# A change to a kernel

A Trainium2 kernel in Tile for eight cores. Each change is traced through the code before it is run; then its result is given, and at the end why.

## The inputs

From the reference program:

~~~python
kernel_name = 'mk_flamingo_gated_d2_seqx_r8_b66513'
~~~

The reference program's inputs, by name, type and shape, before any split over the cores:

~~~text
x: bfloat16 [4, 256, 512]
ctx_4096: bfloat16 [4, 64, 512]
g_xattn: bfloat16 [2]
g_ffn: bfloat16 [2]
L0_xattn_Wq: bfloat16 [512, 4096]
L0_xattn_bq: bfloat16 [4096]
L0_xattn_Wkv: bfloat16 [512, 2048]
L0_xattn_bkv: bfloat16 [2048]
L0_xattn_Wo: bfloat16 [4096, 512]
L0_xattn_bo: bfloat16 [512]
L0_ffn_w_gate_up: bfloat16 [2752, 512]
L0_ffn_w_down: bfloat16 [512, 1376]
L1_xattn_Wq: bfloat16 [512, 4096]
L1_xattn_Wk: bfloat16 [512, 1024]
L1_xattn_Wv: bfloat16 [512, 1024]
L1_xattn_Wo: bfloat16 [4096, 512]
L1_xattn_q_norm_w: bfloat16 [128]
L1_xattn_k_norm_w: bfloat16 [128]
L1_ffn_base_W: bfloat16 [512, 512]
L1_ffn_gate_W: bfloat16 [28, 512]
L1_ffn_lora_A: bfloat16 [28, 8, 512]
L1_ffn_lora_B: bfloat16 [28, 512, 8]
~~~

## The kernel

This version passes the check below.

~~~python
import math
from contextlib import ExitStack
from concourse import bass, mybir
from concourse.libnrt import (
    PhysicalAddress,
    get_dma_mask_from_physical,
    logical_to_physical_core_id,
)
from concourse.masks import make_identity
F32 = mybir.dt.float32
BF = mybir.dt.bfloat16
AF = mybir.ActivationFunctionType
OP = mybir.AluOpType
AX = mybir.AxisListType
PAIRS = ("core_a", "core_b")
ISQ = 128.0 ** -0.5
def input_shard_spec():
    return {
        "x": (PAIRS, None, None),
        "ctx_4096": (PAIRS, None, None),
        "L0_xattn_Wq": (None, "hbm"),
        "L0_xattn_bq": ("hbm",),
        "L0_xattn_Wo": ("hbm", None),
        "L1_xattn_Wq": (None, "hbm"),
        "L1_xattn_Wk": (None, "hbm"),
        "L1_xattn_Wv": (None, "hbm"),
        "L1_xattn_Wo": ("hbm", None),
    }
def _target(arm, rank):
    chip = arm.logical - arm.logical % 8
    dst = logical_to_physical_core_id(
        (chip + rank) % 128, arm.node_id_4, trn_type="TRN2"
    )
    mask = get_dma_mask_from_physical(arm.pa.phys, dst)
    return PhysicalAddress.from_phys(dst), mask
def kernel(tc, ins, outs):
    nc = tc.nc
    out = outs[0][:]
    ins = {k: v[:] for k, v in ins.items()}
    pid = nc.partition_id()
    par = pid % 2
    POOL = mybir.EngineType.Pool
    ET = mybir.EngineType
    with ExitStack() as es:
        cp = es.enter_context(tc.tile_pool(name="const", bufs=1))
        wp = es.enter_context(tc.tile_pool(name="wts", bufs=1))
        ap = es.enter_context(tc.tile_pool(name="acts", bufs=1))
        tp = es.enter_context(tc.tile_pool(name="tmp", bufs=3))
        pt = es.enter_context(
            tc.tile_pool(name="pt", bufs=1, space=bass.MemoryType.PSUM)
        )
        pa = es.enter_context(
            tc.tile_pool(name="pa", bufs=1, space=bass.MemoryType.PSUM)
        )
        ps_scope = ExitStack()
        ps = ps_scope.enter_context(
            tc.tile_pool(name="ps", bufs=4, space=bass.MemoryType.PSUM)
        )
        es.enter_context(tc.manual_schedule(engines={ET.PE, ET.Activation, ET.DVE, ET.Pool, ET.SP}))
        dve, act, pool, pe = nc.vector, nc.scalar, nc.gpsimd, nc.tensor
        def psum():
            return ps.tile([128, 512], F32, tag="s", name="ps_s")
        turn = {"t": 0, "a": 0}
        def bank(pool_, kind, which, shape, dt):
            if which is None:
                which = turn[kind]
                turn[kind] ^= 1
            return pool_.tile(shape, dt, tag=f"{kind}{which}", name=f"ps_{kind}{which}")
        def pst(n=1024, which=None, dt=BF):
            return bank(pt, "t", which, [128, n], dt)
        def acc(which=None):
            return bank(pa, "a", which, [128, 512], F32)
        def copy(eng, dst, src):
            return eng.copy(dst, src) if eng is act else eng.tensor_copy(dst, src)
        ld, ld2, ld3 = nc.sync.dma_start, nc.scalar.dma_start, nc.gpsimd.dma_start
        x_own = ap.tile([128, 512], BF, name="x_own")
        x_oth = ap.tile([128, 512], BF, name="x_oth")
        ctx = ap.tile([128, 512], BF, name="ctx")
        xin = ins["x"]
        ld2(out=x_oth[:], in_=xin[0, bass.ds(128 - par * 128, 128), :])
        act.preload_act_table_set("natural_log_exp_and_others")
        ld(out=x_own[:], in_=xin[0, bass.ds(par * 128, 128), :])
        ld(out=ctx[0:64, :], in_=ins["ctx_4096"][0])
        ld(out=ctx[64:128, :], in_=ins["ctx_4096"][0])
        def kin(w):
            return w.rearrange("(k p) n -> p k n", p=128)
        wk0 = wp.tile([128, 4, 512], BF, tag="wC", name="wk0")
        wv0 = wp.tile([128, 4, 512], BF, tag="wD", name="wv0")
        wkv = kin(ins["L0_xattn_Wkv"])
        ld(out=wk0[:], in_=wkv[:, :, bass.ds(par * 512, 512)])
        ld(out=wv0[:], in_=wkv[:, :, bass.ds(par * 512 + 1024, 512)])
        rows = cp.tile([32, 128], BF, name="rows")
        rows2 = cp.tile([32, 128], BF, name="rows2")
        dve.memset(rows[:], 0.0)
        dve.memset(rows2[:], 0.0)
        wq0 = wp.tile([128, 4, 2048], BF, tag="wA", name="wq0")
        wq0_d = kin(ins["L0_xattn_Wq"])
        for c in range(4):
            ld(out=wq0[:, :, c * 512:(c + 1) * 512], in_=wq0_d[:, :, c * 512:(c + 1) * 512])
        wo0 = wp.tile([128, 16, 512], BF, tag="wB", name="wo0")
        wo0_d = kin(ins["L0_xattn_Wo"])
        for c in range(4):
            ld(out=wo0[:, c * 4:c * 4 + 4, :], in_=wo0_d[:, c * 4:c * 4 + 4, :])
        wg = wp.tile([128, 6, 512], BF, tag="wA2", name="wg")
        wu = wp.tile([128, 6, 512], BF, tag="wU", name="wu")
        gu_d = ins["L0_ffn_w_gate_up"]
        for w, o in ((wg, 0), (wu, 1376)):
            ld(out=w[:, 0:5, :], in_=gu_d[bass.ds(par * 688 + o, 640), :].rearrange("(c p) h -> p c h", p=128))
            ld(out=w[0:48, 5, :], in_=gu_d[bass.ds(par * 688 + (o + 640), 48), :])
        wdn = wp.tile([128, 4, 688], BF, name="wdn")
        ld(out=wdn[:], in_=ins["L0_ffn_w_down"][:, bass.ds(par * 688, 688)].rearrange("(c p) i -> p c i", p=128))
        wgT = [wp.tile([128, 4, 688], BF, name=f"wgT{i}") for i in range(2)]
        wuT = [wp.tile([128, 4, 688], BF, name=f"wuT{i}") for i in range(2)]
        wdT = [wp.tile([128, 6, 512], BF, name=f"wdT{i}") for i in range(2)]
        ident = cp.tile([128, 128], BF, name="ident")
        make_identity(nc, ident[:])
        eps5 = cp.tile([128, 1], F32, name="eps5")
        dve.memset(eps5[:], 1e-5)
        eps6 = cp.tile([128, 1], F32, name="eps6")
        dve.memset(eps6[:], 1e-6)
        lisq = cp.tile([128, 1], F32, name="lisq")
        dve.memset(lisq[:], -0.5 * math.log(128.0))
        ones = cp.tile([128, 1], BF, name="ones")
        dve.memset(ones[:], 1.0)
        ld3(out=rows[16:20, :], in_=ins["L0_xattn_bkv"].rearrange("(h d) -> h d", d=128)[bass.ds(par * 4, 4), :])
        ld3(out=rows[20:24, :], in_=ins["L0_xattn_bkv"].rearrange("(h d) -> h d", d=128)[bass.ds(par * 4 + 8, 4), :])
        ld3(out=rows[0:16, :], in_=ins["L0_xattn_bq"].rearrange("(h d) -> h d", d=128))
        gates = cp.tile([128, 4], BF, name="gates")
        ld3(out=gates[:, 0:2], in_=ins["g_xattn"][None, :].broadcast_to([128, 2]))
        ld3(out=gates[:, 2:4], in_=ins["g_ffn"][None, :].broadcast_to([128, 2]))
        bo = cp.tile([128, 512], BF, name="bo")
        ld3(out=bo[:], in_=ins["L0_xattn_bo"][None, :].broadcast_to([128, 512]))
        ld3(out=rows2[0:1, :], in_=ins["L1_xattn_q_norm_w"][None, :])
        ld3(out=rows2[1:2, :], in_=ins["L1_xattn_k_norm_w"][None, :])
        recv_a = ap.tile([128, 512], BF, name="recv_a")
        recv_x = ap.tile([128, 4, 128], BF, name="recv_x")
        recv_b = ap.tile([128, 512], BF, name="recv_b")
        recv_f = ap.tile([128, 8, 512], BF, name="recv_f")
        pool.memset(recv_f[:], 0.0)
        pool.memset(wdT[0][:, 5, :], 0.0)
        vz = ap.tile([128, 2, 512], BF, name="vz")
        pool.memset(vz[:], 0.0)
        wk1 = wp.tile([128, 4, 512], BF, tag="wC", name="wk1")
        wv1 = wp.tile([128, 4, 512], BF, tag="wD", name="wv1")
        wb = wp.tile([128, 4, 512], BF, name="wb")
        wq1 = wp.tile([128, 4, 2048], BF, tag="wB", name="wq1")
        wo1 = wp.tile([128, 16, 512], BF, tag="wA", name="wo1")
        la = wp.tile([112, 2, 512], BF, name="la")
        gw = wp.tile([28, 512], BF, name="gw")
        lbn = wp.tile([112, 128, 8], BF, tag="wU", name="lbn")
        lbp = wp.tile([112, 8, 128], BF, name="lbp")
        lb = wp.tile([112, 2, 512], BF, name="lb")
        def transpose4(dst, src, eng=dve):
            p = pst(512)
            for k in range(4):
                pe.transpose(p[:, k * 128:(k + 1) * 128], src[:, k * 128:(k + 1) * 128], ident[:])
            copy(eng, dst, p[:].rearrange("p (k t) -> p k t", k=4))
        def ln_stats(src, name):
            st = tp.tile([128, 6], F32, tag="bst", name="st_" + name)
            mv = tp.tile([128, 2], F32, tag="bmv", name="mv_" + name)
            rs = tp.tile([128, 1], F32, tag="brs", name="rs_" + name)
            dve.bn_stats(st[:], src)
            dve.bn_aggr(mv[:], st[:])
            act.activation(rs[:], mv[:, 1:2], AF.Ln, bias=eps5[:])
            act.activation(rs[:], rs[:], AF.Exp, scale=-0.5)
            return mv, rs
        def ln_apply(src, mv, rs, name):
            xl = tp.tile([128, 512], BF, tag="h", name="xl_" + name)
            dve.tensor_scalar(xl[:], src, mv[:, 0:1], rs[:], OP.subtract, OP.mult)
            return xl
        def layernorm(src, name):
            return ln_apply(src, *ln_stats(src, name), name)
        ctxT = ap.tile([128, 4, 128], BF, name="ctxT")
        xT = ap.tile([128, 4, 2, 128], BF, tag="xv", name="xT")
        s1 = ln_stats(x_oth[:], "x1")
        s0 = ln_stats(x_own[:], "x0")
        transpose4(ctxT[:], ctx)
        xl1 = ln_apply(x_oth[:], *s1, "x1")
        xl0 = ln_apply(x_own[:], *s0, "x0")
        transpose4(xT[:, :, 1, :], xl1)
        transpose4(xT[:, :, 0, :], xl0, act)
        bT_ps = pst(1024)
        pe.transpose(bT_ps[:, 0:32], rows[:], ident[0:32, 0:32])
        bT = cp.tile([128, 32], F32, name="bT")
        dve.tensor_copy(bT[:], bT_ps[:, 0:32])
        te = cp.tile([128, 4], F32, name="te")
        tg = cp.tile([128, 4], F32, name="tg")
        act.activation(te[:], gates[:], AF.Exp, scale=-2.0)
        dve.tensor_scalar(te[:], te[:], 1e30, 1.0, OP.min, OP.add)
        dve.reciprocal(te[:], te[:])
        dve.tensor_scalar(tg[:], te[:], 2.0, -1.0, OP.mult, OP.add)
        xb = ap.tile([128, 512], F32, name="xb")
        pool.tensor_scalar(xb[:], bo[:], tg[:, 0:1], None, OP.mult)
        pool.tensor_tensor(xb[:], xb[:], x_own[:], OP.add)
        kT0 = ap.tile([128, 4, 64], BF, name="kT0")
        vT0 = ap.tile([128, 4, 64], BF, name="vT0")
        for w, dst, bcol in ((wk0, kT0, 16), (wv0, vT0, 20)):
            p = acc()
            for h in range(4):
                for k in range(4):
                    pe.matmul(p[:, h * 64:(h + 1) * 64], w[:, k, h * 128:(h + 1) * 128],
                              ctxT[:, k, 0:64], start=k == 0, stop=k == 3)
            dve.tensor_tensor(
                dst[:], p[:, 0:256].rearrange("p (h t) -> p h t", h=4),
                bT[:, bcol:bcol + 4].unsqueeze(2).broadcast_to([128, 4, 64]), OP.add)
        qT0 = ap.tile([128, 16, 2, 128], BF, tag="q", name="qT0")
        vw = ap.tile([128, 8, 512], BF, tag="vo", name="vw")
        pT0 = ap.tile([128, 2, 8, 128], BF, tag="pk", name="pT0")
        def l0_q(t, eng):
            p = psum()
            for j in range(2):
                h = 2 * t + j
                for k in range(4):
                    pe.matmul(p[:, j * 256:(j + 1) * 256], wq0[:, k, h * 128:(h + 1) * 128],
                              xT[:, k, :, :], start=k == 0, stop=k == 3)
            for j in range(2):
                h = 2 * t + j
                src = p[:, j * 256:(j + 1) * 256].rearrange("p (b t) -> p b t", b=2)
                if eng is act:
                    act.activation(qT0[:, h, :, :], src, AF.Identity, bias=bT[:, h:h + 1])
                else:
                    dve.tensor_scalar(qT0[:, h, :, :], src, bT[:, h:h + 1], None, OP.add)
        def l0_vw(j, eng):
            p = psum()
            for i in range(2):
                pe.matmul(p[i * 64:(i + 1) * 64, :], vT0[:, j // 2, :], wo0[:, 2 * j + i, :], start=True, stop=True)
            copy(eng, vw[:, j, :], p[:])
        sc = {}
        def l0_s(blk, half):
            p = acc()
            for i in range(8):
                h = half * 8 + i
                pe.matmul(p[:, i * 64:(i + 1) * 64], qT0[:, h, blk, :], kT0[:, h // 4, :], start=True, stop=True)
            sc[blk, half] = p
        def l0_sa(blk, half):
            p3 = sc[blk, half][:].rearrange("p (h t) -> p h t", h=8)
            mx = tp.tile([128, 8], F32, tag="mx0", name="mx0")
            dve.tensor_reduce(mx[:], p3, AX.X, OP.max)
            sc[blk, half] = (p3, mx)
        def l0_se(blk, half):
            p3, mx = sc[blk, half]
            sb = tp.tile([128, 8, 64], F32, tag="f", name="sb0")
            dve.tensor_tensor(sb[:], p3, mx[:].unsqueeze(2).broadcast_to([128, 8, 64]), OP.subtract)
            e = tp.tile([128, 8, 64], BF, tag="e0", name="e0", bufs=2)
            act.activation(e[:], sb[:], AF.Exp, scale=ISQ)
            sc[blk, half] = e
        def l0_sb(blk, half):
            e = sc[blk, half]
            sm = tp.tile([128, 8], F32, tag="sm0", name="sm0")
            dve.tensor_reduce(sm[:], e[:], AX.X, OP.add)
            rc = tp.tile([128, 8], F32, tag="rc0", name="rc0")
            dve.reciprocal(rc[:], sm[:])
            pn = tp.tile([128, 8, 64], BF, tag="pn0", name="pn0", bufs=4)
            pool.tensor_tensor(pn[:], e[:], rc[:].unsqueeze(2).broadcast_to([128, 8, 64]), OP.mult)
            sc[blk, half] = pn
        def l0_sc(blk, half, eng):
            transpose4(pT0[:, blk, half * 4:half * 4 + 4, :], sc[blk, half][:].rearrange("p h t -> p (h t)"), eng)
        def l0_out(blk, last=True):
            p = acc()
            for j in range(8):
                pe.matmul(p[:], pT0[:, blk, j, :], vw[:, j, :], start=j == 0, stop=last and j == 7)
            return p
        for t, eng in enumerate((act, dve, act, dve)):
            l0_q(t, eng)
        l0_q(4, act)
        l0_s(1, 0)
        l0_s(0, 0)
        l0_sa(1, 0)
        l0_se(1, 0)
        l0_q(5, act)
        l0_sa(0, 0)
        l0_sb(1, 0)
        l0_q(6, act)
        l0_se(0, 0)
        l0_q(7, act)
        l0_sb(0, 0)
        with tc.collective(
            replica_groups=[list(range(8))],
            shared_outs=[recv_a[:], recv_x[:], recv_b[:], recv_f[:], wgT[1][:], wuT[1][:], wdT[1][:]],
            sems=7,
        ) as cc:
            def send_partner(dst, src, slot):
                for arm in tc.SwitchCoreId([POOL]):
                    pa_, mask = _target(arm, (arm.logical % 8) ^ 1)
                    cc.remote_dma(dst, src, remote_sem=cc.sems[slot], pid=pa_.pnc, routing_id=pa_.rid, dma_engine_mask=mask)
            def recv(dst, slot):
                cc.wait_inc(cc.sems[slot], 16, acquire=[dst])
            def warm(n):
                p = psum()
                for _ in range(n):
                    pe.matmul(p[:], ident[:], vw[:, 0, :], start=True, stop=True)
            def t_tile():
                return ps.tile([128, 1024], BF, tag="s", name="ps_tt")
            def gu_transpose(src, dst, c, eng):
                p = t_tile()
                for i, n in ((0, 128), (1, 128 if c < 4 else 48)):
                    for k in range(4):
                        pe.transpose(p[:, (i * 4 + k) * 128:(i * 4 + k) * 128 + n], src[0:n, c + i, k * 128:(k + 1) * 128], ident[0:n, 0:n])
                if c < 4:
                    copy(eng, dst[:, :, c * 128:(c + 2) * 128].rearrange("p k (i t) -> p k i t", t=128),
                         p[:].rearrange("p (i k t) -> p k i t", k=4, t=128))
                else:
                    copy(eng, dst[:, :, 512:640], p[:, 0:512].rearrange("p (k t) -> p k t", t=128))
                    copy(eng, dst[:, :, 640:688], p[:, 512:1024].rearrange("p (k t) -> p k t", t=128)[:, :, 0:48])
            def dn_transpose(c, eng):
                p = t_tile()
                for i, n in ((0, 128), (1, 128 if c < 4 else 48)):
                    for k in range(4):
                        o = (c + i) * 128
                        pe.transpose(p[0:n, (i * 4 + k) * 128:(i * 4 + k + 1) * 128], wdn[:, k, o:o + n], ident[:])
                if c < 4:
                    copy(eng, wdT[0][:, c:c + 2, :].rearrange("p c t -> p (c t)"), p[:])
                else:
                    copy(eng, wdT[0][:, 4, :], p[:, 0:512])
                    return copy(eng, wdT[0][0:48, 5, :], p[0:48, 512:1024])
            l0_vw(0, act)
            l0_vw(1, act)
            l0_s(1, 1)
            l0_s(0, 1)
            l0_vw(2, act)
            l0_sa(1, 1)
            l0_se(1, 1)
            l0_sc(1, 0, act)
            l0_vw(3, act)
            l0_sa(0, 1)
            l0_sb(1, 1)
            l0_vw(4, act)
            l0_vw(5, act)
            l0_se(0, 1)
            l0_sb(0, 1)
            gu_transpose(wg, wgT[0], 0, act)
            l0_vw(6, dve)
            l0_sc(1, 1, dve)
            l0_vw(7, act)
            gu_transpose(wg, wgT[0], 4, dve)
            gu_transpose(wg, wgT[0], 2, act)
            l0_sc(0, 0, dve)
            p1 = l0_out(1)
            snd_a = ap.tile([128, 512], BF, tag="snd", name="snd_a")
            act.copy(snd_a[:], p1[:])
            send_partner(recv_a[:], snd_a[:], 0)
            recv(recv_a[:], 0)
            send_partner(wgT[1][:], wgT[0][:], 4)
            recv(wgT[1][:], 4)
            l0_sc(0, 1, dve)
            p0 = l0_out(0, last=False)
            gu_transpose(wu, wuT[0], 0, act)
            pe.matmul(p0[:], ident[:], recv_a[:], start=False, stop=True)
            x2 = ap.tile([128, 512], F32, tag="r24", name="x2")
            dve.scalar_tensor_tensor(x2[:], p0[:], tg[:, 0:1], xb[:], OP.mult, OP.add)
            gu_transpose(wu, wuT[0], 2, act)
            s2 = ln_stats(x2[:], "x2")
            gu_transpose(wu, wuT[0], 4, dve)
            act.preload_act_table_set("silu_and_others")
            xl2 = ln_apply(x2[:], *s2, "x2")
            send_partner(wuT[1][:], wuT[0][:], 5)
            recv(wuT[1][:], 5)
            dn_transpose(0, act)
            dn_transpose(2, act)
            x2T = ap.tile([128, 4, 128], BF, tag="x24", name="x2T")
            transpose4(x2T[:], xl2)
            hT = ap.tile([128, 12, 128], BF, name="hT")
            def ffn0_g(half, c0, c1):
                pg, pu = psum(), psum()
                for w, p in ((wgT[half], pg), (wuT[half], pu)):
                    for c in range(c0, c1):
                        n = 128 if c < 5 else 48
                        for k in range(4):
                            pe.matmul(p[0:n, (c - c0) * 128:(c - c0 + 1) * 128], w[:, k, c * 128:c * 128 + n], x2T[:, k, :],
                                      start=k == 0, stop=k == 3)
                for a, b, n in ((c0, min(c1, 5), 128),) + (((5, 6, 48),) if c1 == 6 else ()):
                    sl = slice((a - c0) * 128, (b - c0) * 128)
                    sg = tp.tile([128, 512], F32, tag="f", name="sg")
                    act.activation(sg[0:n, sl], pg[0:n, sl], AF.Silu)
                    dve.tensor_tensor(hT[0:n, half * 6 + a:half * 6 + b, :].rearrange("p c t -> p (c t)"), sg[0:n, sl], pu[0:n, sl], OP.mult)
            wd_last = dn_transpose(4, dve)
            ffn0_g(0, 0, 3)
            send_partner(wdT[1][:], wdT[0][:], 6)
            recv(wdT[1][:], 6)
            for w, n in ((wk1, "L1_xattn_Wk"), (wv1, "L1_xattn_Wv")):
                for k in range(4):
                    w_ = ld(out=w[:, k, :], in_=kin(ins[n])[:, k, :])
                    if w is wk1 and k == 0:
                        tc.add_manual_dep(w_.ins, wd_last.ins.name,
                                          mybir.DependencyInfo(mybir.DependencyClass.Sync, mybir.DependencyReason.DATA),
                                          reason="the transposed FFN0 weights go first")
            for q in range(4):
                ld(out=lbn[q * 28:(q + 1) * 28, :, :], in_=ins["L1_ffn_lora_B"][:, q * 128:(q + 1) * 128, :])
            pool.tensor_copy(lbp[:], lbn[:].rearrange("e o r -> e r o"))
            for c in range(4):
                ld(out=wb[:, c, :], in_=ins["L1_ffn_base_W"].rearrange("(c p) d -> p c d", p=128)[:, c, :])
            wq1_d = kin(ins["L1_xattn_Wq"])
            for c in range(4):
                for k in range(4):
                    ld(out=wq1[:, k, c * 512:(c + 1) * 512], in_=wq1_d[:, k, c * 512:(c + 1) * 512])
            wo1_d = kin(ins["L1_xattn_Wo"])
            for c in range(16):
                ld(out=wo1[:, c, :], in_=wo1_d[:, c, :])
            for i in range(2):
                ld(out=la[:, i, :], in_=ins["L1_ffn_lora_A"].rearrange("e r d -> (e r) d")[i * 112:(i + 1) * 112, :])
            ld(out=gw[:], in_=ins["L1_ffn_gate_W"])
            for i in range(2):
                for q in range(4):
                    ld(out=lb[:, i, q * 128:(q + 1) * 128], in_=lbp[q * 28 + i * 14:q * 28 + i * 14 + 14, :, :])
            ffn0_g(0, 3, 6)
            ffn0_g(1, 0, 3)
            ffn0_g(1, 3, 6)
            act.preload_act_table_set("natural_log_exp_and_others")
            py = acc()
            for half in range(2):
                for c in range(6):
                    n = 128 if c < 5 else 48
                    pe.matmul(py[:], hT[0:n, half * 6 + c, :], wdT[half][0:n, c, :], start=half == 0 and c == 0, stop=half == 1 and c == 5)
            x3 = ap.tile([128, 512], F32, name="x3")
            dve.scalar_tensor_tensor(x3[:], py[:], tg[:, 2:3], x2[:], OP.mult, OP.add)
            b2 = pst(1024)
            pe.transpose(b2[:, 0:32], rows2[:], ident[0:32, 0:32])
            wqk = cp.tile([128, 1], F32, name="wqk")
            kT1 = ap.tile([128, 4, 384], BF, tag="pk", name="kT1")
            v1 = ap.tile([128, 2, 512], BF, tag="xv", name="v1")
            def kv_mm(srcT, which):
                pk, pv = psum(), psum()
                for p, w in ((pk, wk1), (pv, wv1)):
                    for k in range(4):
                        pe.matmul(p[:], srcT[:, k, :], w[:, k, :], start=k == 0, stop=k == 3)
                return pk, pv
            def kv_a(pkv, which):
                pk, pv = pkv
                ksq = tp.tile([128, 512], F32, tag="f", name="ksq")
                act.activation(ksq[:], pk[:], AF.Square)
                if which == 2:
                    act.copy(vz[0:64, 0, :], pv[0:64, :])
                    act.copy(vz[64:128, 1, :], pv[64:128, :])
                else:
                    act.copy(v1[:, which, :], pv[:])
                ss = tp.tile([128, 4], F32, tag="kss", name="kss")
                dve.tensor_reduce(ss[:], ksq[:].rearrange("p (h d) -> p h d", h=4), AX.X, OP.add)
                rk = tp.tile([128, 4], F32, tag="rk", name="rk")
                act.activation(rk[:], ss[:], AF.Ln, bias=eps6[:], scale=1.0 / 128)
                act.activation(rk[:], rk[:], AF.Exp, scale=-0.5)
                kn = tp.tile([128, 512], BF, tag="h", name="kn")
                dve.tensor_tensor(kn[:].rearrange("p (h d) -> p h d", h=4), pk[:].rearrange("p (h d) -> p h d", h=4),
                                  rk[:].unsqueeze(2).broadcast_to([128, 4, 128]), OP.mult)
                return kn
            def kv_b(kn, which):
                p = pst(512)
                for h in range(4):
                    pe.transpose(p[:, h * 128:(h + 1) * 128], kn[:, h * 128:(h + 1) * 128], ident[:])
                p3 = p[:].rearrange("p (h t) -> p h t", h=4)
                if which == 2:
                    dve.tensor_scalar(kT1[:, :, 0:64], p3[:, :, 0:64], wqk[:], None, OP.mult)
                    dve.tensor_scalar(kT1[:, :, 320:384], p3[:, :, 0:64], wqk[:], None, OP.mult)
                else:
                    o = 64 + which * 128
                    dve.tensor_scalar(kT1[:, :, o:o + 128], p3, wqk[:], None, OP.mult)
            wbT = wp.tile([128, 4, 4, 128], BF, name="wbT")
            laT = wp.tile([128, 4, 252], BF, name="laT")
            def wb_transpose(c, eng):
                p = t_tile()
                for i in range(2):
                    for k in range(4):
                        pe.transpose(p[:, (i * 4 + k) * 128:(i * 4 + k + 1) * 128], wb[:, c + i, k * 128:(k + 1) * 128], ident[:])
                copy(eng, wbT[:, :, c:c + 2, :].rearrange("p k i t -> p i k t"), p[:].rearrange("p (i k t) -> p i k t", i=2, k=4))
            def la_transpose(eng):
                p = pst(1024)
                for src, n, o in ((la[:, 0, :], 112, 0), (la[:, 1, :], 112, 112), (gw[:], 28, 224)):
                    for k in range(4):
                        pe.transpose(p[:, k * 252 + o:k * 252 + o + n], src[:, k * 128:(k + 1) * 128], ident[0:n, 0:n])
                act.activation(laT[:].rearrange("p k n -> p (k n)"), p[:, 0:1008], AF.Copy, scale=2.0)
            wb_transpose(0, act)
            pk = kv_mm(ctxT, 2)
            s3 = ln_stats(x3[:], "x3")
            xl3 = ln_apply(x3[:], *s3, "x3")
            x3T = ap.tile([128, 4, 128], BF, name="x3T")
            warm(2)
            transpose4(x3T[:], xl3)
            send_partner(recv_x[:], x3T[:], 1)
            b2s = cp.tile([128, 2], F32, name="b2s")
            dve.tensor_copy(b2s[:], b2[:, 0:2])
            dve.tensor_tensor(wqk[:], b2s[:, 0:1], b2s[:, 1:2], OP.mult)
            kn2 = kv_a(pk, 2)
            pk = kv_mm(x3T, 0)
            kn0 = kv_a(pk, 0)
            kv_b(kn2, 2)
            qT1 = ap.tile([128, 2, 16, 128], BF, tag="q", name="qT1")
            rq = ap.tile([128, 2, 16], F32, name="rq")
            sqs = {}
            def l1_q(blk, g, srcT, p=None):
                p = p or psum()
                for j in range(4):
                    h = g * 4 + j
                    for k in range(4):
                        pe.matmul(p[:, j * 128:(j + 1) * 128], wq1[:, k, h * 128:(h + 1) * 128], srcT[:, k, :],
                                  start=k == 0, stop=k == 3)
                dst = qT1[:, blk, g * 4:g * 4 + 4, :].rearrange("p h t -> p (h t)")
                copy((act, dve)[g % 2], dst, p[:])
                sq = tp.tile([128, 512], BF, tag="qsq", name="qsq", bufs=6)
                pool.tensor_tensor(sq[:], dst, dst, OP.mult)
                sqs[blk, g] = sq
            def l1_rq(blk, g0, g1, prs=None):
                prs = prs or pst(512, None, F32)
                for g in range(g0, g1):
                    for j in range(4):
                        o = (g - g0) * 4 + j
                        pe.matmul(prs[:, o:o + 1], sqs[blk, g][:, j * 128:(j + 1) * 128], ones[:], start=True, stop=True)
                r = rq[:, blk, g0 * 4:g1 * 4]
                act.activation(r, prs[:, 0:(g1 - g0) * 4], AF.Ln, bias=eps6[:], scale=1.0 / 128)
                act.activation(r, r, AF.Exp, bias=lisq[:], scale=-0.5)
            wb_transpose(2, act)
            l1_q(0, 0, x3T)
            l1_q(0, 1, x3T)
            kv_b(kn0, 0)
            recv(recv_x[:], 1)
            pk = kv_mm(recv_x, 1)
            kn1 = kv_a(pk, 1)
            l1_q(1, 0, recv_x)
            l1_q(1, 1, recv_x)
            kv_b(kn1, 1)
            oT1 = ap.tile([128, 2, 16, 128], BF, tag="vo", name="oT1")
            units = [(blk, g, jj) for blk in (1, 0) for g in range(4) for jj in range(2)]
            st = {}
            def at_a(u):
                blk, g, jj = units[u]
                h0 = g * 4 + jj * 2
                if u < 2:
                    p = [psum()[:, 0:320] for _ in range(2)]
                else:
                    p2 = ps2.tile([128, 2, 512], F32, tag="s2", name="ps_s2")
                    p = [p2[:, i, 0:320] for i in range(2)]
                m2 = tp.tile([128, 2], F32, tag="m2", name="m2")
                for i in range(2):
                    o = 64 if i == 0 else 0
                    pe.matmul(p[i], qT1[:, blk, h0 + i, :], kT1[:, g, o:o + 320], start=True, stop=True)
                if u < 2:
                    for i in range(2):
                        dve.tensor_reduce(m2[:, i:i + 1], p[i], AX.X, OP.max)
                else:
                    dve.tensor_reduce(m2[:], p2[:, :, 0:320], AX.X, OP.max)
                st[u] = [p, m2]
            def at_e(u):
                blk, g, jj = units[u]
                h0 = g * 4 + jj * 2
                p, m2 = st[u]
                pr = tp.tile([128, 2, 320], BF, tag="pr", name="pr", bufs=4)
                nb = tp.tile([128, 2], F32, tag="nb", name="nb")
                sm = tp.tile([128, 2], F32, tag="sm", name="sm")
                dve.scalar_tensor_tensor(nb[:], m2[:], -1.0, rq[:, blk, h0:h0 + 2], OP.mult, OP.mult)
                for i in range(2):
                    act.activation(pr[:, i, :], p[i], AF.Exp, bias=nb[:, i:i + 1],
                                   scale=rq[:, blk, h0 + i:h0 + i + 1], accum_out=sm[:, i:i + 1])
                st[u] = [pr, sm]
            def at_r(u):
                rc = tp.tile([128, 2], F32, tag="rc", name="rc")
                dve.reciprocal(rc[:], st[u][1][:])
                st[u].append(rc)
            def at_n(u):
                pr, _, rc = st[u]
                for i, eng in enumerate((pool if 1 < u < 14 else dve, dve)):
                    eng.tensor_scalar(pr[:, i, :], pr[:, i, :], rc[:, i:i + 1], None, OP.mult)
            def at_b(u):
                pr = st[u][0][:].rearrange("p i k -> p (i k)")
                p = pst(640, 0)
                for dcol, scol in ((0, 0), (128, 384), (256, 128), (384, 512), (512, 256)):
                    pe.transpose(p[:, dcol:dcol + 128], pr[:, scol:scol + 128], ident[:])
                pT = tp.tile([128, 640], BF, tag="pT", name="pT")
                dve.tensor_copy(pT[:], p[:, 0:640])
                st[u] = pT
            po = {}
            def at_c(u):
                blk, g, jj = units[u]
                pT = st.pop(u)
                if jj == 0:
                    po[blk, g] = acc(1) if g % 2 == 0 else pst(512, 1, F32)
                if u == n - 1:
                    po[blk, g] = acc(1)
                o = po[blk, g][:, jj * 256:(jj + 1) * 256]
                gs = slice(g * 128, (g + 1) * 128)
                pe.matmul(o, v1[:, 0, gs], pT[:, 0:256], start=True, stop=False, skip_group_check=True)
                pe.matmul(o, v1[:, 1, gs], pT[:, 256:512], start=False, stop=False, skip_group_check=True)
                for i in range(2):
                    pe.matmul(o[:, i * 128:(i + 1) * 128], vz[:, i, gs], pT[:, 512:640], start=False, stop=True,
                              skip_group_check=True)
                if u >= n - 2:
                    h0 = g * 4 + jj * 2
                    copy((act, dve)[jj], oT1[:, blk, h0:h0 + 2, :].rearrange("p h t -> p (h t)"), o)
                elif jj == 1:
                    act.copy(oT1[:, blk, g * 4:g * 4 + 4, :].rearrange("p h t -> p (h t)"), po[blk, g][:])
            outp = {}
            def at_d(u):
                blk, g, jj = units[u]
                if blk not in outp:
                    outp[blk] = acc(0)
                p = outp[blk]
                for h in range(g * 4 + jj * 2, g * 4 + jj * 2 + 2):
                    pe.matmul(p[:], oT1[:, blk, h, :], wo1[:, h, :], start=h == 0, stop=h == 15)
            snd_b = ap.tile([128, 512], BF, tag="snd", name="snd_b")
            n = len(units)
            l1_q(1, 2, recv_x, acc(0))
            l1_rq(1, 0, 1)
            at_a(0)
            at_e(0)
            at_a(1)
            at_e(1)
            l1_q(1, 3, recv_x, acc(1))
            l1_rq(1, 1, 2)
            at_r(0)
            at_n(0)
            l1_q(0, 2, x3T, acc(0))
            l1_q(0, 3, x3T, pst(512, 1, F32))
            ps_scope.close()
            ps2 = es.enter_context(tc.tile_pool(name="ps2", bufs=2, space=bass.MemoryType.PSUM))
            for u in range(n + 4):
                if u + 2 < n:
                    at_a(u + 2)
                if u + 1 < n:
                    at_r(u + 1)
                if u == 11:
                    act.copy(snd_b[:], outp[1][:])
                    send_partner(recv_b[:], snd_b[:], 2)
                    recv(recv_b[:], 2)
                if u + 2 < n:
                    at_e(u + 2)
                if u + 1 < n:
                    at_n(u + 1)
                for v in {10: (6, 7), 11: ()}.get(u, (u - 4,) if u >= 4 else ()):
                    if v == n - 2:
                        pe.matmul(outp[0][:], ident[:], recv_b[:], start=False, stop=False)
                    at_d(v)
                if 1 <= u <= n:
                    at_c(u - 1)
                if u < n:
                    at_b(u)
                if u == 0:
                    l1_rq(1, 2, 4, acc(0))
                if u == 2:
                    l1_rq(0, 0, 4, acc(0))
            q0 = outp[0]
            def warm4(n):
                p = acc()
                for _ in range(n):
                    pe.matmul(p[:], ident[:], wo1[:, 0, :], start=True, stop=True)
            x4 = ap.tile([128, 512], F32, tag="r24", name="x4")
            sx = tp.tile([128, 1], F32, tag="sx", name="sx")
            nmu = tp.tile([128, 1], F32, tag="nmu", name="nmu")
            dve.scalar_tensor_tensor(x4[:], q0[:], tg[:, 1:2], x3[:], OP.mult, OP.add, accum_out=sx[:])
            la_transpose(act)
            warm4(4)
            dve.tensor_scalar(nmu[:], sx[:], -1.0 / 512, None, OP.mult)
            xl4 = tp.tile([128, 512], BF, tag="h", name="xl4")
            dve.tensor_scalar(xl4[:], x4[:], nmu[:], None, OP.add)
            sv = tp.tile([128, 1], F32, tag="sv", name="sv")
            jk = tp.tile([128, 512], F32, tag="f", name="jk")
            act.activation(jk[:], x4[:], AF.Square, bias=nmu[:], accum_out=sv[:])
            rs4 = tp.tile([128, 1], F32, tag="rs4", name="rs4")
            act.activation(rs4[:], sv[:], AF.Ln, bias=eps5[:], scale=1.0 / 512)
            act.activation(rs4[:], rs4[:], AF.Exp, scale=-0.5)
            rh = tp.tile([128, 3], F32, tag="rh", name="rh")
            x4T = ap.tile([128, 4, 128], BF, tag="x24", name="x4T")
            transpose4(x4T[:], xl4)
            dve.tensor_scalar(rh[:, 0:1], rs4[:], 0.5, None, OP.mult)
            dve.tensor_scalar(rh[:, 1:2], rs4[:], -0.5, None, OP.mult)
            dve.tensor_scalar(rh[:, 2:3], rs4[:], tg[:, 3:4], None, OP.mult)
            warm4(2)
            pl, pf = acc(), pst(512, None, F32)
            for o, n in ((224, 28), (0, 224)):
                for k in range(4):
                    pe.matmul(pl[:, o:o + n], x4T[:, k, :], laT[:, k, o:o + n], start=k == 0, stop=k == 3)
            for k in range(4):
                pe.matmul(pf[:], x4T[:, k, :], wbT[:, k, :, :].rearrange("p c t -> p (c t)"), start=k == 0, stop=False)
            lg = pl[:, 224:252]
            m8 = tp.tile([128, 8], F32, tag="m8", name="m8")
            dve.max(m8[:], lg)
            nm = tp.tile([128, 1], F32, tag="nm", name="nm")
            dve.tensor_scalar(nm[:], m8[:, 0:1], rh[:, 1:2], None, OP.mult)
            ex = tp.tile([128, 28], F32, tag="ex", name="ex")
            act.activation(ex[:], lg, AF.Exp, bias=nm[:], scale=rh[:, 0:1])
            gm = tp.tile([128, 28], F32, tag="gm", name="gm")
            gs_ = tp.tile([128, 1], F32, tag="gs", name="gs")
            dve.scalar_tensor_tensor(gm[:], lg, m8[:, 1:2], ex[:], OP.is_ge, OP.mult, accum_out=gs_[:])
            gr = tp.tile([128, 1], F32, tag="gr", name="gr")
            dve.reciprocal(gr[:], gs_[:])
            hl = tp.tile([128, 28, 8], BF, tag="hl", name="hl")
            dve.scalar_tensor_tensor(hl[:], pl[:, 0:224].rearrange("p (e r) -> p e r", r=8), gr[:],
                                     gm[:].unsqueeze(2).broadcast_to([128, 28, 8]), OP.mult, OP.mult)
            hlT = tp.tile([112, 2, 128], BF, tag="hlT", name="hlT")
            warm4(2)
            p = pst(512)
            hl2 = hl[:].rearrange("p e r -> p (e r)")
            for i in range(2):
                pe.transpose(p[0:112, i * 128:(i + 1) * 128], hl2[:, i * 112:(i + 1) * 112], ident[:])
            dve.tensor_copy(hlT[:], p[0:112, 0:256].rearrange("p (i t) -> p i t", i=2))
            for i in range(2):
                pe.matmul(pf[:], hlT[:, i, :], lb[:, i, :], start=False, stop=i == 1)
            y = ap.tile([128, 512], BF, name="y")
            dve.scalar_tensor_tensor(y[:], pf[:], rh[:, 2:3], x4[:], OP.mult, OP.add)
            for arm in tc.SwitchCoreId([POOL]):
                me = arm.logical % 8
                if me == 0:
                    cc.wait_inc(cc.sems[3], 7 * 8, acquire=[recv_f[:]])
                else:
                    pa_, mask = _target(arm, 0)
                    engs = [e for e in range(16) if mask >> e & 1][:8]
                    cc.remote_dma(recv_f[:, me, :], y[:], remote_sem=cc.sems[3], pid=pa_.pnc, routing_id=pa_.rid,
                                  dma_engine_mask=sum(1 << e for e in engs))
            of = out.rearrange("b s d -> (b s) d").rearrange("(r p) d -> p r d", p=128)
            nc.scalar.dma_start(out=of[:, 0, :], in_=y[:])
            nc.sync.dma_start(out=of[:, 1:8, :], in_=recv_f[:, 1:8, :])
~~~

## The check

Each version is built for the chip and then run in the instruction-level simulator with its race detector on. The run must end, and the outputs must be finite and agree with the reference within bounds. A version can fail by a data race, a semaphore race, a deadlock, NaN or inf, wrong values, a read of memory that it has not written, or a refusal by the build. The simulator fills memory that was never written with NaN and refuses most reads of bytes that still belong to an earlier tile. Tile gives a tile its slot at its first write; tiles of one tag take their slots in the order in which the code first writes them, while other ready work may be reordered; a deadlock over slots is found when the kernel is built.

## Change 1, to the kernel above

~~~diff
--- before.py
+++ after.py
@@ -135,8 +135,9 @@
         recv_a = ap.tile([128, 512], BF, name="recv_a")
         recv_x = ap.tile([128, 4, 128], BF, name="recv_x")
         recv_b = ap.tile([128, 512], BF, name="recv_b")
-        recv_f = ap.tile([128, 8, 512], BF, name="recv_f")
-        pool.memset(recv_f[:], 0.0)
+        recv_f = [ap.tile([128, 8, 256], BF, name=f"recv_f{j}") for j in range(2)]
+        for j in range(2):
+            pool.memset(recv_f[j][:], 0.0)
         pool.memset(wdT[0][:, 5, :], 0.0)
         vz = ap.tile([128, 2, 512], BF, name="vz")
         pool.memset(vz[:], 0.0)
@@ -276,8 +277,8 @@
         l0_sb(0, 0)
         with tc.collective(
             replica_groups=[list(range(8))],
-            shared_outs=[recv_a[:], recv_x[:], recv_b[:], recv_f[:], wgT[1][:], wuT[1][:], wdT[1][:]],
-            sems=7,
+            shared_outs=[recv_a[:], recv_x[:], recv_b[:], recv_f[0][:], recv_f[1][:], wgT[1][:], wuT[1][:], wdT[1][:]],
+            sems=8,
         ) as cc:
             def send_partner(dst, src, slot):
                 for arm in tc.SwitchCoreId([POOL]):
@@ -386,6 +387,9 @@
                                           reason="the transposed FFN0 weights go first")
             for q in range(4):
                 ld(out=lbn[q * 28:(q + 1) * 28, :, :], in_=ins["L1_ffn_lora_B"][:, q * 128:(q + 1) * 128, :])
+            for i in range(2):
+                ld(out=la[:, i, :], in_=ins["L1_ffn_lora_A"].rearrange("e r d -> (e r) d")[i * 112:(i + 1) * 112, :])
+            ld(out=gw[:], in_=ins["L1_ffn_gate_W"])
             pool.tensor_copy(lbp[:], lbn[:].rearrange("e o r -> e r o"))
             for c in range(4):
                 ld(out=wb[:, c, :], in_=ins["L1_ffn_base_W"].rearrange("(c p) d -> p c d", p=128)[:, c, :])
@@ -396,9 +400,6 @@
             wo1_d = kin(ins["L1_xattn_Wo"])
             for c in range(16):
                 ld(out=wo1[:, c, :], in_=wo1_d[:, c, :])
-            for i in range(2):
-                ld(out=la[:, i, :], in_=ins["L1_ffn_lora_A"].rearrange("e r d -> (e r) d")[i * 112:(i + 1) * 112, :])
-            ld(out=gw[:], in_=ins["L1_ffn_gate_W"])
             for i in range(2):
                 for q in range(4):
                     ld(out=lb[:, i, q * 128:(q + 1) * 128], in_=lbp[q * 28 + i * 14:q * 28 + i * 14 + 14, :, :])
@@ -472,7 +473,7 @@
             s3 = ln_stats(x3[:], "x3")
             xl3 = ln_apply(x3[:], *s3, "x3")
             x3T = ap.tile([128, 4, 128], BF, name="x3T")
-            warm(2)
+            la_transpose(act)
             transpose4(x3T[:], xl3)
             send_partner(recv_x[:], x3T[:], 1)
             b2s = cp.tile([128, 2], F32, name="b2s")
@@ -485,7 +486,7 @@
             qT1 = ap.tile([128, 2, 16, 128], BF, tag="q", name="qT1")
             rq = ap.tile([128, 2, 16], F32, name="rq")
             sqs = {}
-            def l1_q(blk, g, srcT, p=None):
+            def l1_q(blk, g, srcT, p=None, eng=None):
                 p = p or psum()
                 for j in range(4):
                     h = g * 4 + j
@@ -493,7 +494,7 @@
                         pe.matmul(p[:, j * 128:(j + 1) * 128], wq1[:, k, h * 128:(h + 1) * 128], srcT[:, k, :],
                                   start=k == 0, stop=k == 3)
                 dst = qT1[:, blk, g * 4:g * 4 + 4, :].rearrange("p h t -> p (h t)")
-                copy((act, dve)[g % 2], dst, p[:])
+                copy(eng or (act, dve)[g % 2], dst, p[:])
                 sq = tp.tile([128, 512], BF, tag="qsq", name="qsq", bufs=6)
                 pool.tensor_tensor(sq[:], dst, dst, OP.mult)
                 sqs[blk, g] = sq
@@ -559,7 +560,7 @@
                     eng.tensor_scalar(pr[:, i, :], pr[:, i, :], rc[:, i:i + 1], None, OP.mult)
             def at_b(u):
                 pr = st[u][0][:].rearrange("p i k -> p (i k)")
-                p = pst(640, 0)
+                p = pst(640, 0) if u < n - 2 else ps2.tile([128, 2048], BF, tag="s2", name="ps_t2")
                 for dcol, scol in ((0, 0), (128, 384), (256, 128), (384, 512), (512, 256)):
                     pe.transpose(p[:, dcol:dcol + 128], pr[:, scol:scol + 128], ident[:])
                 pT = tp.tile([128, 640], BF, tag="pT", name="pT")
@@ -598,53 +599,63 @@
             l1_q(1, 2, recv_x, acc(0))
             l1_rq(1, 0, 1)
             at_a(0)
+            l1_rq(1, 1, 2)
             at_e(0)
             at_a(1)
             at_e(1)
             l1_q(1, 3, recv_x, acc(1))
-            l1_rq(1, 1, 2)
             at_r(0)
             at_n(0)
             l1_q(0, 2, x3T, acc(0))
-            l1_q(0, 3, x3T, pst(512, 1, F32))
+            at_b(0)
             ps_scope.close()
             ps2 = es.enter_context(tc.tile_pool(name="ps2", bufs=2, space=bass.MemoryType.PSUM))
-            for u in range(n + 4):
+            for u in range(n - 1):
                 if u + 2 < n:
                     at_a(u + 2)
-                if u + 1 < n:
-                    at_r(u + 1)
+                at_r(u + 1)
                 if u == 11:
                     act.copy(snd_b[:], outp[1][:])
                     send_partner(recv_b[:], snd_b[:], 2)
                     recv(recv_b[:], 2)
+                    x3b = ap.tile([128, 512], F32, name="x3b")
                 if u + 2 < n:
                     at_e(u + 2)
-                if u + 1 < n:
-                    at_n(u + 1)
-                for v in {10: (6, 7), 11: ()}.get(u, (u - 4,) if u >= 4 else ()):
-                    if v == n - 2:
-                        pe.matmul(outp[0][:], ident[:], recv_b[:], start=False, stop=False)
-                    at_d(v)
-                if 1 <= u <= n:
+                at_n(u + 1)
+                if u >= 4 and u != 11:
+                    at_d(u - 4)
+                if u == 1:
+                    l1_q(0, 3, x3T, pst(512, 1, F32), act)
+                if u >= 1:
                     at_c(u - 1)
-                if u < n:
+                if u >= 1:
                     at_b(u)
+                if u == 10:
+                    at_d(7)
                 if u == 0:
                     l1_rq(1, 2, 4, acc(0))
                 if u == 2:
                     l1_rq(0, 0, 4, acc(0))
+            pool.tensor_scalar(x3b[:], recv_b[:], tg[:, 1:2], None, OP.mult)
+            pool.tensor_tensor(x3b[:], x3b[:], x3[:], OP.add)
+            at_d(n - 5)
+            at_b(n - 1)
+            at_c(n - 2)
+            at_d(n - 4)
+            at_c(n - 1)
+            at_d(n - 3)
+            at_d(n - 2)
+            at_d(n - 1)
             q0 = outp[0]
-            def warm4(n):
-                p = acc()
+            def warm4(n, b):
+                p = acc(b)
                 for _ in range(n):
                     pe.matmul(p[:], ident[:], wo1[:, 0, :], start=True, stop=True)
             x4 = ap.tile([128, 512], F32, tag="r24", name="x4")
             sx = tp.tile([128, 1], F32, tag="sx", name="sx")
             nmu = tp.tile([128, 1], F32, tag="nmu", name="nmu")
-            dve.scalar_tensor_tensor(x4[:], q0[:], tg[:, 1:2], x3[:], OP.mult, OP.add, accum_out=sx[:])
-            la_transpose(act)
-            warm4(4)
+            dve.scalar_tensor_tensor(x4[:], q0[:], tg[:, 1:2], x3b[:], OP.mult, OP.add, accum_out=sx[:])
+            warm4(5, 1)
             dve.tensor_scalar(nmu[:], sx[:], -1.0 / 512, None, OP.mult)
             xl4 = tp.tile([128, 512], BF, tag="h", name="xl4")
             dve.tensor_scalar(xl4[:], x4[:], nmu[:], None, OP.add)
@@ -660,13 +671,13 @@
             dve.tensor_scalar(rh[:, 0:1], rs4[:], 0.5, None, OP.mult)
             dve.tensor_scalar(rh[:, 1:2], rs4[:], -0.5, None, OP.mult)
             dve.tensor_scalar(rh[:, 2:3], rs4[:], tg[:, 3:4], None, OP.mult)
-            warm4(2)
-            pl, pf = acc(), pst(512, None, F32)
+            warm4(2, 1)
+            pl, pf = acc(0), pst(512, None, F32)
             for o, n in ((224, 28), (0, 224)):
                 for k in range(4):
                     pe.matmul(pl[:, o:o + n], x4T[:, k, :], laT[:, k, o:o + n], start=k == 0, stop=k == 3)
             for k in range(4):
-                pe.matmul(pf[:], x4T[:, k, :], wbT[:, k, :, :].rearrange("p c t -> p (c t)"), start=k == 0, stop=False)
+                pe.matmul(pf[:], x4T[:, k, :], wbT[:, k, :, :].rearrange("p c t -> p (c t)"), start=k == 0, stop=k == 3)
             lg = pl[:, 224:252]
             m8 = tp.tile([128, 8], F32, tag="m8", name="m8")
             dve.max(m8[:], lg)
@@ -677,31 +688,38 @@
             gm = tp.tile([128, 28], F32, tag="gm", name="gm")
             gs_ = tp.tile([128, 1], F32, tag="gs", name="gs")
             dve.scalar_tensor_tensor(gm[:], lg, m8[:, 1:2], ex[:], OP.is_ge, OP.mult, accum_out=gs_[:])
+            hl = tp.tile([128, 28, 8], BF, tag="hl", name="hl")
+            dve.tensor_tensor(hl[:], pl[:, 0:224].rearrange("p (e r) -> p e r", r=8),
+                              gm[:].unsqueeze(2).broadcast_to([128, 28, 8]), OP.mult)
+            hlT = tp.tile([112, 2, 128], BF, tag="hlT", name="hlT")
+            warm4(2, 1)
             gr = tp.tile([128, 1], F32, tag="gr", name="gr")
             dve.reciprocal(gr[:], gs_[:])
-            hl = tp.tile([128, 28, 8], BF, tag="hl", name="hl")
-            dve.scalar_tensor_tensor(hl[:], pl[:, 0:224].rearrange("p (e r) -> p e r", r=8), gr[:],
-                                     gm[:].unsqueeze(2).broadcast_to([128, 28, 8]), OP.mult, OP.mult)
-            hlT = tp.tile([112, 2, 128], BF, tag="hlT", name="hlT")
-            warm4(2)
+            dve.tensor_tensor(gr[:], gr[:], rh[:, 2:3], OP.mult)
             p = pst(512)
             hl2 = hl[:].rearrange("p e r -> p (e r)")
             for i in range(2):
                 pe.transpose(p[0:112, i * 128:(i + 1) * 128], hl2[:, i * 112:(i + 1) * 112], ident[:])
             dve.tensor_copy(hlT[:], p[0:112, 0:256].rearrange("p (i t) -> p i t", i=2))
-            for i in range(2):
-                pe.matmul(pf[:], hlT[:, i, :], lb[:, i, :], start=False, stop=i == 1)
-            y = ap.tile([128, 512], BF, name="y")
-            dve.scalar_tensor_tensor(y[:], pf[:], rh[:, 2:3], x4[:], OP.mult, OP.add)
-            for arm in tc.SwitchCoreId([POOL]):
-                me = arm.logical % 8
-                if me == 0:
-                    cc.wait_inc(cc.sems[3], 7 * 8, acquire=[recv_f[:]])
-                else:
-                    pa_, mask = _target(arm, 0)
-                    engs = [e for e in range(16) if mask >> e & 1][:8]
-                    cc.remote_dma(recv_f[:, me, :], y[:], remote_sem=cc.sems[3], pid=pa_.pnc, routing_id=pa_.rid,
-                                  dma_engine_mask=sum(1 << e for e in engs))
+            base = ap.tile([128, 512], F32, tag="snd", name="base")
+            dve.scalar_tensor_tensor(base[:], pf[:], rh[:, 2:3], x4[:], OP.mult, OP.add)
+            y = [ap.tile([128, 256], BF, name=f"y{j}") for j in range(2)]
+            for j in range(2):
+                p = ps2.tile([128, 2, 512], F32, tag="s2", name="ps_y")
+                for i in range(2):
+                    pe.matmul(p[:, 0, 0:256], hlT[:, i, :], lb[:, i, j * 256:(j + 1) * 256], start=i == 0, stop=i == 1)
+                dve.scalar_tensor_tensor(y[j][:], p[:, 0, 0:256], gr[:], base[:, j * 256:(j + 1) * 256], OP.mult, OP.add)
             of = out.rearrange("b s d -> (b s) d").rearrange("(r p) d -> p r d", p=128)
-            nc.scalar.dma_start(out=of[:, 0, :], in_=y[:])
-            nc.sync.dma_start(out=of[:, 1:8, :], in_=recv_f[:, 1:8, :])
+            for j in range(2):
+                for arm in tc.SwitchCoreId([POOL]):
+                    me = arm.logical % 8
+                    if me == 0:
+                        cc.wait_inc(cc.sems[(3, 7)[j]], 7 * 8, acquire=[recv_f[j][:]])
+                    else:
+                        pa_, mask = _target(arm, 0)
+                        engs = [e for e in range(16) if mask >> e & 1][:8]
+                        cc.remote_dma(recv_f[j][:, me, :], y[j][:], remote_sem=cc.sems[(3, 7)[j]], pid=pa_.pnc, routing_id=pa_.rid,
+                                      dma_engine_mask=sum(1 << e for e in engs))
+                sl = slice(j * 256, (j + 1) * 256)
+                nc.scalar.dma_start(out=of[:, 0, sl], in_=y[j][:])
+                nc.sync.dma_start(out=of[:, 1:8, sl], in_=recv_f[j][:, 1:8, :])
~~~

### Trace

1. The diff, in order.
 - `recv_f` becomes two tiles of [128, 8, 256], each memset on Pool.
 - `shared_outs` lists both halves, and `sems` goes from 7 to 8.
 - The `la` and `gw` loads move ahead of the `lbp` copy and the `wb` loads.
 - `warm(2)` before `transpose4(x3T[:], xl3)` becomes `la_transpose(act)`, which uses PSUM tags t0/t1 and writes `laT`.
 - `l1_q` gains `eng`.
 - `at_b` takes an `s2` slot for u ≥ 14.
 - `l1_rq(1, 1, 2)` moves up. `at_b(0)` moves before `ps_scope.close()`. `l1_q(0, 3, ...)` moves to u == 1.
 - The loop runs `range(n - 1)`, with its tail written out. `x3b` replaces the `recv_b` identity matmul.
 - `warm4` takes a bank, and `pl` is `acc(0)`.
 - The gate reciprocal is folded into `gr`, and `base` uses tag "snd".
 - `y` and the final send are split in two, on semaphores 3 and 7.

2. Receive halves. `recv_f[0]` and `recv_f[1]` hold 8·256·2 = 4096 bytes each, 8192 together, as before. Each is memset before the collective. Core 0 waits for 7·8 = 56 on semaphore 3, then 56 on semaphore 7. Each of seven senders uses `[:8]` engines, so 8 increments reach each semaphore. `(3, 7)[j]` gives distinct indices and `sems=8` makes 7 valid. Slots 0, 1, 2, 4, 5 and 6 serve the other sends. The counts close.

3. Moved loads. `la` and `gw` have tags of their own, so their loads wait for no slot. The SP queue issues them after the `lbn` loads. They come before `la_transpose` in the code, which names the same tiles, so the RAW dependence is tracked. No memory question remains here.

4. `la_transpose(act)` at the new place. Its bank comes from `p = pst(1024)` with `which` None, so `bank` reads `turn["t"]` and flips it. The removed `warm(2)` took `psum()`, in tag "s", and left `turn["t"]` alone. Which tiles hold t0 and t1 around this point?
 - `b2 = pst(1024)` is allocated after `x3`. Call its tag t_k; the turn becomes 1−k.
 - `wb_transpose(0, act)` uses `t_tile()`, tag "s". `kv_mm(ctxT, 2)` uses `psum()`. The layernorm uses SBUF only. None of these flips the turn.
 - `la_transpose` takes t_(1−k); the turn becomes k.
 - `transpose4(x3T[:], xl3)` calls `pst(512)` and takes t_k, which is the tag of `b2`.
 The pool `pt` has `bufs=1`, so t_k is one slot.

5. When is `b2` released? PE writes it with `pe.transpose(b2[:, 0:32], rows2[:], ident[0:32, 0:32])`. Its only reader is `dve.tensor_copy(b2s[:], b2[:, 0:2])`, placed after `transpose4(x3T[:], xl3)` and `send_partner(recv_x[:], x3T[:], 1)`. A release depends on all accessors of the tile, so t_k is free only after that copy.

6. Where does that copy stand on DVE? `transpose4` defaults to `eng=dve` and ends in `copy(eng, dst, ...)`, which is the DVE copy into `x3T`. It is written before the `b2s` copy. `tc.manual_schedule(engines={ET.PE, ET.Activation, ET.DVE, ET.Pool, ET.SP})` names DVE, so its instructions keep the written order. The Trainium skill's VectorE queue is strict FIFO as well, so nothing overtakes at run time. Following the chain:
 - PE's first transpose into the new t_k tile needs the release of `b2`.
 - That release needs the `b2s` copy on DVE.
 - The `b2s` copy stands behind the `x3T` copy on DVE.
 - The `x3T` copy needs the PE transposes.
 This is a closed cycle. Before the change, `x3T` took t_(1−k) and `b2` kept t_k until `kv_b(kn2, 2)`, after the `b2s` copy, so no cycle existed.

7. Could the parity come out otherwise? Three successive None calls (`b2`, `la_transpose`, `x3T`) alternate whatever the initial value, so the first and third always match. Explicit `which` calls do not flip, and none lies between. Could the `b2s` copy be hoisted? Its data is ready early, so only a free reordering of DVE would break the cycle, and the manual schedule covers that engine.

8. Attention reorder. At u = 0, `at_a(2)`, `at_r(1)`, `at_e(2)`, `at_n(1)` and `l1_rq(1, 2, 4, acc(0))` run; `at_b(0)` is already issued. At u = 1, `l1_q(0, 3)` takes t1, `at_c(0)` takes `acc(1)`, and `at_b(1)` takes t0. At u = 2, `l1_rq(0, 0, 4)` has `sqs[0, 3]`. At u = 3, `at_c(2)` takes t1, after the ACT copy of `l1_q(0, 3)`. At u = 10, `at_d(6)` and later `at_d(7)` finish `outp[1]` for the copy at u = 11. At u = 14, `at_b(14)` takes an `s2` slot whose unit has already been through its exponentials. The tail covers `at_d(11)` to `at_d(15)`, each after its `at_c`. It closes.

9. Output algebra. `x3b` = `tg1`·`recv_b` + `x3`, replacing the matmul that added `recv_b` under the same gate. `gr`·`rh2` scales the LoRA sum, and `base` carries the rest. The values match. `x3b` reads SBUF only, so Pool is legal. Growth is `x3b` 2048 bytes and tag "snd" 1024 bytes; a rough total near 205,000 bytes stays under about 208 KiB by more than 5 KiB.

10. Weighing. The one fault found is the t_k slot cycle among `b2`, the `x3T` transposes and the `b2s` copy. It holds on every run under the kept engine order and comes before the later hunks matter. The forecast is a slot deadlock found at the build.

Verdict before the run: it deadlocks (chance of passing: 5 in 100).

### Result

The version deadlocked.

~~~text
concourse.bass_interp.DeadlockException: Deadlock detected!
Tile ps_t1_2969 (needed by I-2970, InstMatmult from kernel.py::157) is waiting for a slot of tag 't1' of pool 'pt' (bufs=1); all of that tag's slots are held by ps_t1_2918.
If the tiles on a line above must be live at the same time, raise bufs= for their tag or give some of them another tag.
Core 0, ins I-2971, InstMatmult from kernel.py::157 deadlocked waiting for instruction I-2970, InstMatmult from kernel.py::157 to start in instruction I-2971
Core 0, ins I-2972, InstMatmult from kernel.py::157 deadlocked waiting for instruction I-2971, InstMatmult from kernel.py::157 to start in instruction I-2972
Core 0, ins I-2974, InstTensorCopy from kernel.py::74 deadlocked waiting for instruction I-2972, InstMatmult from kernel.py::157 to complete in instruction I-2974
Core 0, ins I-2974, InstTensorCopy from kernel.py::74 deadlocked waiting for instruction I-2971, InstMatmult from kernel.py::157 to complete in instruction I-2974
Core 0, ins I-2974, InstTensorCopy from kernel.py::74 deadlocked waiting for instruction I-2970, InstMatmult from
~~~

## Trying a fix

Steps 4 to 6 found it: likely ps_t1_2918 is b2, and ps_t1_2969 the tile of the x3T transposes, whose I-2970 waits while copy I-2974 waits on I-2970 to I-2972. The cut message does not reach the b2s copy. That copy has to precede x3T's copy on DVE.

~~~diff
--- before.py
+++ after.py
@@ -418,4 +418,7 @@
             pe.transpose(b2[:, 0:32], rows2[:], ident[0:32, 0:32])
             wqk = cp.tile([128, 1], F32, name="wqk")
+            b2s = cp.tile([128, 2], F32, name="b2s")
+            dve.tensor_copy(b2s[:], b2[:, 0:2])
+            dve.tensor_tensor(wqk[:], b2s[:, 0:1], b2s[:, 1:2], OP.mult)
             kT1 = ap.tile([128, 4, 384], BF, tag="pk", name="kT1")
             v1 = ap.tile([128, 2, 512], BF, tag="xv", name="v1")
@@ -477,7 +480,4 @@
             transpose4(x3T[:], xl3)
             send_partner(recv_x[:], x3T[:], 1)
-            b2s = cp.tile([128, 2], F32, name="b2s")
-            dve.tensor_copy(b2s[:], b2[:, 0:2])
-            dve.tensor_tensor(wqk[:], b2s[:, 0:1], b2s[:, 1:2], OP.mult)
             kn2 = kv_a(pk, 2)
             pk = kv_mm(x3T, 0)
~~~

The b2s copy needs only the transpose of rows2, so b2 frees t1 before the x3T transposes ask for it. The later t tiles alternate with every reader written earlier, the s2 slots of units 14 and 15 are past their exponentials, and six qsq slots cover the live squares. No tile is added; a count of SBUF gives about 206,500 of about 212,800 bytes. The remaining risk is a race or a second fault in the split sends or the attention tail. Chance of passing: 86 in 100.

The patched version passed the check.

The run confirms that reading `b2` before the `x3T` transposes frees the slot in time; the patched version was not run on a chip. The patch cures the fault and keeps every hunk of the change. It gives up only a little freedom: the `b2s` copy and the `wqk` product now stand ahead of `ln_stats(x3[:], "x3")` on DVE. The passed check covers the other hunks together, none of them alone. The later t tiles do not strictly alternate: `l1_rq(1, 1, 2)` and `at_b(0)` both take t0, and so does every `at_b` before unit 14; what holds is that each old tile's readers are written before the next tile of its tag.

## Why change 1 failed

The rule is that a tile's slot is freed only after all accessors of the tile. It comes from the tools, and `bufs=1` of pool `pt` leaves a later tile of the same tag no other slot. Before the change, `warm(2)` took its bank through `psum()`, which leaves the turn alone, so `x3T` fell on the other tag and t1 was next wanted only after the `b2s` copy.

On a chip. The build stops while the instructions are being ordered, so no program exists and nothing reaches a chip.

The trace in hindsight. The forecast of the trace was right. Steps 4 to 6 decided it. Step 4 left the parity open as t_k; counting the calls from the start gives t1, as the message prints. Step 9 set down "near 205,000 bytes" without an addition; with small tiles padded to 32 bytes the sum is about 206,240, about 6,600 under about 212,800, so its margin claim holds. The patched version passed with only the `b2s` and `wqk` lines moved, which for this check agrees with what steps 2, 3, 8 and 9 conclude.

To carry over. When a change adds or removes a call that takes a tile from alternating single-buffer tags, recount which tag each later call gets, and check that no access of the old tile waits, through data or through the kept order of an engine, for anything that needs the new tile.
